# Rework of the expert (MoE) phase: per-tile expert weight staging, transposed hidden layer with fused bias, and earlier tail fills split over two DMA queues

A Trainium2 kernel in raw Bass, reviewed for correctness before it was run.

## The reference

~~~python
import numpy as np
import jax
import jax.numpy as jnp
def _softmax(x, axis=-1):
    return jax.nn.softmax(x, axis=axis)
def _gelu(x):
    return jax.nn.gelu(x, approximate=True)
def _silu(x):
    return jax.nn.silu(x)
def _sigmoid(x):
    return jax.nn.sigmoid(x)
def _layernorm(x, axis=-1, eps=1e-05):
    m = jnp.mean(x, axis=axis, keepdims=True)
    v = jnp.var(x, axis=axis, keepdims=True)
    return (x - m) / jnp.sqrt(v + eps)
def _scatter_add(tgt, idx, src, axis=0):
    return tgt.at[idx].add(src)
def _segment_sum(src, seg, n):
    return jax.ops.segment_sum(src, seg, n)
kernel_name = 'mk_audio_tower_d1_tok_audfeat512_r4_d1231c'
def setup_inputs(seed: int=0):
    np.random.seed(seed)
    _w = jnp.asarray
    def _rec_inputs():
        import jax
        import jax.numpy as jnp
        _rk = jax.random.key(seed)
        x = -0.000125008 + 0.999885 * jax.random.normal(jax.random.fold_in(_rk, 1), (32, 256, 128), jnp.float32)
        return x
    x = _rec_inputs()
    def _L0_tok_setup():
        import jax, jax.numpy as jnp
        import numpy as np
        OFFSETS = np.array([-2, -1, 0, 1, 2], dtype=np.int32)
        STRIDE = 1
        def _valid_window_indices(T):
            t = np.arange(0, T, STRIDE, dtype=np.int32)
            idx = t[:, None] + OFFSETS[None, :]
            valid = np.all((idx >= 0) & (idx < T), axis=1)
            return jnp.asarray(idx[valid])
        key = jax.random.key(seed)
        kx, kw = jax.random.split(key)
        B, T, F, K, U = (32, 512, 128, len(OFFSETS), 128)
        x = jax.random.normal(kx, (B, T, F), dtype=jnp.float32)
        W = jax.random.normal(kw, (K * F, U), dtype=jnp.float32) * (1.0 / np.sqrt(K * F))
        b = jnp.zeros((U,), dtype=jnp.float32)
        return {'x': x, 'W': W, 'b': b}
    _L0_tok_all = _L0_tok_setup()
    _L0_tok_in = {k: v for k, v in _L0_tok_all.items() if k in ('W', 'b')}
    del _L0_tok_all
    def _L0_attn_setup():
        import jax, jax.numpy as jnp
        import numpy as np
        EPS = 1e-05
        key = jax.random.key(seed)
        ks = jax.random.split(key, 5)
        B, T, D = (2, 1024, 128)
        x = jax.random.normal(ks[0], (B, T, D), dtype=jnp.float32)
        w_qkv = jax.random.normal(ks[1], (D, 3 * D), dtype=jnp.float32) * (1.0 / np.sqrt(D))
        w_out = jax.random.normal(ks[2], (D, D), dtype=jnp.float32) * (1.0 / np.sqrt(D))
        b_out = jnp.zeros((D,), dtype=jnp.float32)
        gamma = jnp.ones((D,), dtype=jnp.float32)
        beta = jnp.zeros((D,), dtype=jnp.float32)
        return {'x': x, 'w_qkv': w_qkv, 'w_out': w_out, 'b_out': b_out, 'gamma': gamma, 'beta': beta}
    _L0_attn_all = _L0_attn_setup()
    _L0_attn_in = {k: v for k, v in _L0_attn_all.items() if k in ('w_qkv', 'w_out', 'b_out', 'gamma', 'beta')}
    del _L0_attn_all
    def _L0_ffn_setup():
        import jax, jax.numpy as jnp
        import numpy as np
        B, S, H, E, F = (4, 512, 128, 8, 128)
        key = jax.random.key(seed)
        k = jax.random.split(key, 7)
        x = jax.random.normal(k[0], (B, S, H), dtype=jnp.float32)
        Wr = jax.random.normal(k[1], (H, E), dtype=jnp.float32) / np.sqrt(H)
        br = jnp.zeros((E,), dtype=jnp.float32)
        W1 = jax.random.normal(k[2], (E, H, F), dtype=jnp.float32) / np.sqrt(H)
        b1 = jnp.zeros((E, F), dtype=jnp.float32)
        W2 = jax.random.normal(k[3], (E, F, H), dtype=jnp.float32) / np.sqrt(F)
        b2 = jnp.zeros((E, H), dtype=jnp.float32)
        return {'x': x, 'Wr': Wr, 'br': br, 'W1': W1, 'b1': b1, 'W2': W2, 'b2': b2}
    _L0_ffn_all = _L0_ffn_setup()
    _L0_ffn_in = {k: v for k, v in _L0_ffn_all.items() if k in ('Wr', 'br', 'W1', 'b1', 'W2', 'b2')}
    del _L0_ffn_all
    return {'x': x, 'L0_tok_W': _L0_tok_in['W'], 'L0_tok_b': _L0_tok_in['b'], 'L0_attn_w_qkv': _L0_attn_in['w_qkv'], 'L0_attn_w_out': _L0_attn_in['w_out'], 'L0_attn_b_out': _L0_attn_in['b_out'], 'L0_attn_gamma': _L0_attn_in['gamma'], 'L0_attn_beta': _L0_attn_in['beta'], 'L0_ffn_Wr': _L0_ffn_in['Wr'], 'L0_ffn_br': _L0_ffn_in['br'], 'L0_ffn_W1': _L0_ffn_in['W1'], 'L0_ffn_b1': _L0_ffn_in['b1'], 'L0_ffn_W2': _L0_ffn_in['W2'], 'L0_ffn_b2': _L0_ffn_in['b2']}
def reference(x, L0_tok_W, L0_tok_b, L0_attn_w_qkv, L0_attn_w_out, L0_attn_b_out, L0_attn_gamma, L0_attn_beta, L0_ffn_Wr, L0_ffn_br, L0_ffn_W1, L0_ffn_b1, L0_ffn_W2, L0_ffn_b2):
    import jax
    import jax.numpy as jnp
    def _L0_tok_ref(x, W, b):
        import jax, jax.numpy as jnp
        import numpy as np
        OFFSETS = np.array([-2, -1, 0, 1, 2], dtype=np.int32)
        STRIDE = 1
        def _valid_window_indices(T):
            t = np.arange(0, T, STRIDE, dtype=np.int32)
            idx = t[:, None] + OFFSETS[None, :]
            valid = np.all((idx >= 0) & (idx < T), axis=1)
            return jnp.asarray(idx[valid])
        B, T, F = x.shape
        idx = _valid_window_indices(T)
        win = x[:, idx, :]
        Tp, K = idx.shape
        win = win.reshape(B, Tp, K * F)
        return jnp.einsum('btd,du->btu', win, W) + b
    def _L0_attn_ref(x, w_qkv, w_out, b_out, gamma, beta):
        import jax, jax.numpy as jnp
        import numpy as np
        EPS = 1e-05
        B, T, D = x.shape
        H = 8
        hd = D // H
        scale = 1.0 / jnp.sqrt(jnp.asarray(hd, x.dtype))
        residual = x
        mu = jnp.mean(x, axis=-1, keepdims=True)
        var = jnp.mean((x - mu) ** 2, axis=-1, keepdims=True)
        xn = (x - mu) / jnp.sqrt(var + EPS) * gamma + beta
        qkv = (xn @ w_qkv).reshape(B, T, 3, H, hd)
        q, k, v = (qkv[:, :, 0], qkv[:, :, 1], qkv[:, :, 2])
        attn = jnp.einsum('bthd,bshd->bhts', q, k) * scale
        causal = jnp.triu(jnp.ones((T, T), dtype=bool), k=1)
        attn = jnp.where(causal[None, None], -jnp.inf, attn)
        attn = jax.nn.softmax(attn, axis=-1)
        out = jnp.einsum('bhts,bshd->bthd', attn, v).reshape(B, T, D)
        out = out @ w_out + b_out
        return out + residual
    def _L0_ffn_ref(x, Wr, br, W1, b1, W2, b2):
        import jax, jax.numpy as jnp
        import numpy as np
        B, S, H, E, F = (4, 512, 128, 8, 128)
        b, s, h = x.shape
        xt = x.reshape(-1, h)
        logits = xt @ Wr + br
        probs = jax.nn.softmax(logits, axis=-1)
        G = jnp.max(probs, axis=-1)
        idx = jnp.argmax(probs, axis=-1)
        h1 = jax.nn.relu(jnp.einsum('nh,ehf->nef', xt, W1) + b1)
        eo = jnp.einsum('nef,efh->neh', h1, W2) + b2
        Eout = jnp.take_along_axis(eo, idx[:, None, None], axis=1)[:, 0, :]
        y = G[:, None] * Eout
        return y.reshape(b, s, h)
    h = _L0_tok_ref(x, L0_tok_W, L0_tok_b)
    h = h + _L0_attn_ref(_layernorm(h, axis=-1), L0_attn_w_qkv, L0_attn_w_out, L0_attn_b_out, L0_attn_gamma, L0_attn_beta)
    h = h + _L0_ffn_ref(_layernorm(h, axis=-1), L0_ffn_Wr, L0_ffn_br, L0_ffn_W1, L0_ffn_b1, L0_ffn_W2, L0_ffn_b2)
    return h
_drawn_inputs = setup_inputs
def setup_inputs(seed=0):
    import zlib
    import numpy as np
    out = dict(_drawn_inputs(seed))
    spreads = {'L0_tok_b': (0.0, 0.1),
     'L0_attn_b_out': (0.0, 0.1),
     'L0_attn_gamma': (1.0, 0.2),
     'L0_attn_beta': (0.0, 0.1),
     'L0_ffn_br': (0.0, 0.1),
     'L0_ffn_b1': (0.0, 0.569),
     'L0_ffn_b2': (0.0, 0.415)}
    factors = {}
    for name, (base, spread) in spreads.items():
        noise = np.random.default_rng([zlib.crc32(name.encode()), seed]).standard_normal(out[name].shape)
        drawn = base * np.exp(spread * noise) if base else spread * noise
        out[name] = jnp.asarray(drawn.astype(out[name].dtype))
    for name, factor in factors.items():
        out[name] = (out[name] * factor).astype(out[name].dtype)
    return out
~~~

## The kernel before

This version passed the check below.

Parts that the change does not touch are left out, as marked.

~~~python
from contextlib import ExitStack
import concourse.bass as bass
from concourse import mybir
F32 = mybir.dt.float32
BF16 = mybir.dt.bfloat16
I32 = mybir.dt.int32
ALU = mybir.AluOpType
ACT = mybir.ActivationFunctionType
AX = mybir.AxisListType
EPS = 1e-5
HEADS = 8
NEG = -1e30
UNROLL = 4
def build(nc, x, tok_w, tok_b, w_qkv, w_out, b_out, gamma, beta, w_r, b_r, w_1, b_1, w_2, b_2, out):
    NB, TIN, D = x.shape
    TAPS = tok_w.shape[0] // D
    T = TIN - TAPS + 1
    HALF = T // 2
    HD = D // HEADS
    E = w_r.shape[1]
    TOKENS = NB * T
    TRI = 3 * HALF
    REC = 2 * D + 2
    GATE, IDCOL = 2 * D, 2 * D + 1
    BIN = 64 * 128
    TILES = TOKENS // 128 + E - 1
    PAD_TILE = E * BIN // 128
    NO_TOKEN = 1 << 20
    PARTS = 3
    ROWS = 6 * HD
    STACKS = [(0, 0, 1, ((0, 2), (1, 2 * HD))), (1, 0, 3, ((0, 2), (1, HD))), (1, 2 * HD, 4, ((0, 2), (1, HD))),
              (0, 4 * HD, 0, ((2 * HD, 2), (1, HD))), (1, 4 * HD, 3, ((2 * HD, 2), (1, HD)))]
    MROWS = ROWS + PARTS
    LAST = 7
    assert TOKENS % 128 == 0 and T % 2 == 0 and TOKENS + 128 <= BIN and D == 128 and E == 8
    bins = nc.dram_tensor("bins", [E * BIN + 128, REC], F32, kind="Internal").ap()
    splits = nc.dram_tensor("splits", [2, 2 * PARTS, 128, T], BF16, kind="Internal").ap()
    with ExitStack() as ctx:
        def sb(name, shape, dt=F32):
            return ctx.enter_context(nc.sbuf_tensor(name, shape, dt))
        def sem(name):
            return ctx.enter_context(nc.semaphore(name))
        tok_w_sb = sb("tok_w_sb", [128, TAPS, D])
        w_qkv_sb = sb("w_qkv_sb", [128, 3 * D])
        w_out_sb = sb("w_out_sb", [128, D])
        gamma_sb = sb("gamma_sb", [128, 1])
        beta_sb = sb("beta_sb", [128, 1])
        tok_b_sb = sb("tok_b_sb", [128, D])
        b_out_sb = sb("b_out_sb", [1, D])
        w_r_sb = sb("w_r_sb", [128, D])
        b_r_sb = sb("b_r_sb", [128, E])
        lg = sb("lg", [128, 2, E])
        w_1_sb = sb("w_1_sb", [128, E * D])
        w_2_sb = sb("w_2_sb", [128, E * D])
        b_1_sb = sb("b_1_sb", [1, E * D])
        b_2_sb = sb("b_2_sb", [1, E * D])
        w_raw = sb("w_raw", [128, 2, D])
        w_q = sb("w_q", [128, D])
        w_k = sb("w_k", [128, D])
        w_v = sb("w_v", [128, D])
        gamma_q = sb("gamma_q", [128, 1])
        qk_bias = sb("qk_bias", [128, 2])
        v_bias = sb("v_bias", [128, 1])
        o_bias_row = sb("o_bias_row", [1, D])
        o_bias = sb("o_bias", [128, 2, D])
        ident = sb("ident", [128, 128])
        ident_bf = sb("ident_bf", [128, 128], BF16)
        causal = sb("causal", [128, 2, HALF], BF16)
# ... lines 69 to 96 left out
        Q = sb("Q", [128, 4, HEADS, T], BF16)
        K = sb("K", [128, 4, HEADS, T], BF16)
        V = sb("V", [128, 4, 2, HEADS, 32])
# ... lines 100 to 104 left out
        P = sb("P", [128, HEADS, TRI])
# ... lines 106 to 117 left out
        lexp = sb("lexp", [128, 2, 2, E])
        lsum = sb("lsum", [128, 2])
        hit = sb("hit", [128, 2, E])
        first = sb("first", [128, 2])
        onehot = sb("onehot", [128, 2, 2, E], BF16)
        pos = sb("pos", [128, 2, E])
        pos_own = sb("pos_own", [128, 2, E])
        slot_f = sb("slot_f", [128, 2])
        slot = sb("slot", [128, 4, 2], I32)
        RING = 8
        tile_in = sb("tile_in", [128, RING, REC])
        tT = sb("tT", [128, 2, 128])
        hid = sb("hid", [128, 2, D])
        hidT = sb("hidT", [128, 2, 128])
        y = sb("y", [128, 4, D])
        count = sb("count", [1, E])
        count_i = sb("count_i", [1, E], I32)
        tiles_i = sb("tiles_i", [1, E], I32)
        tiles_f = sb("tiles_f", [1, E])
        tiles_end = sb("tiles_end", [1, E])
        one_e = sb("one_e", [1, E])
        tile_no_i = sb("tile_no_i", [1, TILES], I32)
        tile_no = sb("tile_no", [1, TILES])
        passed = sb("passed", [1, TILES, E])
        skipped = sb("skipped", [1, TILES, E])
        expert_f = sb("expert_f", [1, TILES])
        start_f = sb("start_f", [1, TILES])
# ... lines 145 to 151 left out
        ps = ctx.enter_context(nc.psum_tensor("ps", [128, 8, 512], F32))
# ... lines 153 to 170 left out
        max_in = [sem(f"max_in{n}") for n in range(2)]
        trn_ps, exp_sb, sel_sb, av_ps = sem("trn_ps"), sem("exp_sb"), sem("sel_sb"), sem("av_ps")
        oT_sb, o_ps, rsum_sb, cn_sb = sem("oT_sb"), sem("o_ps"), sem("rsum_sb"), sem("cn_sb")
        cT_ps, cT_sb, proj_ps, h2_sb = sem("cT_ps"), sem("cT_sb"), sem("proj_ps"), sem("h2_sb")
        st2, mv2_sb, pool_var2, rstd2_sb, z3_sb = (sem(n) for n in ("st2", "mv2_sb", "pool_var2", "rstd2_sb", "z3_sb"))
        z3T_ps, z3T_sb, lg_ps, lg_sb = (sem(n) for n in ("z3T_ps", "z3T_sb", "lg_ps", "lg_sb"))
        lmax_sb, ldiff_sb, lexp_sb, lsum_sb, gate_sb = (sem(n) for n in ("lmax_sb", "ldiff_sb", "lexp_sb", "lsum_sb", "gate_sb"))
        hit_sb, first_sb, onehot_sb = sem("hit_sb"), sem("first_sb"), sem("onehot_sb")
        rank_ps, pos_sb, slots_moved, own_sb, slotf_sb, slot_sb = (sem(n) for n in ("rank_ps", "pos_sb", "slots_moved", "own_sb", "slotf_sb", "slot_sb"))
        id_sb, token_moved = sem("id_sb"), sem("token_moved")
        scattered = [sem(f"scattered{n}") for n in range(4)]
        s_plan = sem("s_plan")
        passed_waits = sem("passed_waits")
        s_plan2 = sem("s_plan2")
        s_ptail = sem("s_ptail")
        pad_in = sem("pad_in")
        tail_in = sem("tail_in")
        t_in = [sem(f"t_in{n}") for n in range(RING)]
        tT_ps, tT_sb, hid_ps, hid_sb, hidT_ps, hidT_sb, y_ps, y_sb = (
            sem(n) for n in ("tT_ps", "tT_sb", "hid_ps", "hid_sb", "hidT_ps", "hidT_sb", "y_ps", "y_sb"))
        y_out = [sem(f"y_out{n}") for n in range(4)]
        class Row:
            def __init__(self, k, r, unroll=UNROLL):
                self.k, self.r, self.unroll = k, r, unroll
                self.n = unroll * k + r
                self.ap = bass.ds(self.n, 1)
            def lag(self, d):
                return Row(self.k, self.r - d, self.unroll)
            def live(self, rows=NB):
                return not isinstance(self.k, int) or 0 <= self.n < rows
        def wait_apart(eng):
            eng.sem_inc(passed_waits, 1)
        def wait(eng, s, b, per=1, upto=None, rows=NB):
            upto = per if upto is None else upto
            if isinstance(b.k, int):
                n, upto = (b.n, upto) if b.n < rows else (rows - 1, per)
                if per * n + upto > 0:
                    eng.wait_ge(s, per * n + upto)
            else:
                eng.wait_ge(s, b.k * (per * b.unroll) + (per * b.r + upto))
                if eng is nc.sync:
                    wait_apart(eng)
        def wait_dma(eng, ring, b, dmas=1, rows=NB):
            m = len(ring)
            if isinstance(b.k, int):
                if b.n >= 0:
                    eng.wait_ge(ring[b.n % m], 16 * dmas * (b.n // m + 1))
            else:
                eng.wait_ge(ring[b.r % m], b.k * (16 * dmas * b.unroll // m) + 16 * dmas * (b.r // m + 1))
                if eng is nc.sync:
                    wait_apart(eng)
        def split(c, n):
            return parts[:, c, 2 - n:4 + n:1 + 2 * n, :]
        def bass_diag(a):
            return bass.AP(a.tensor, a.offset, [list(a.ap[0]), [T, 2], [1, HALF]])
        def pipeline(eng, step):
            start = LAST + 3
            loops = (NB - 2 - start) // UNROLL
# ... lines 229 to 233 left out
            for i in range(start + loops * UNROLL, NB + LAST):
                step(Row(0, i))
        def pipeline_b(eng, step, upto, lag=0):
            start = RING
            loops = (TILES - start) // RING
            for t in range(start):
                if t >= lag:
                    step(Row(0, t - lag, RING))
            with eng.Fori(0, loops) as k:
                for j in range(RING):
                    step(Row(k, start + j - lag, RING))
            for t in range(start + loops * RING, TILES + upto):
                step(Row(0, t - lag, RING))
        block = ctx.enter_context(nc.Block())
        @block.sync
        def _(sp):
            for dst, src in (
                (tok_w_sb[:], tok_w.rearrange("(k f) u -> f k u", k=TAPS)),
                (tok_b_sb[:], tok_b.rearrange("(a u) -> a u", a=1).partition_broadcast(128)),
                (w_qkv_sb[:], w_qkv),
                (gamma_sb[:], gamma.rearrange("(p a) -> p a", a=1)),
                (beta_sb[:], beta.rearrange("(p a) -> p a", a=1)),
                (w_out_sb[:], w_out),
                (b_out_sb[:], b_out.rearrange("(a u) -> a u", a=1)),
                (w_r_sb[:, 0:E], w_r),
                (b_r_sb[:], b_r.rearrange("(a u) -> a u", a=1).partition_broadcast(128)),
            ):
                sp.dma_start(dst, src).then_inc(loads, 16)
            def load_x(b):
                wait(sp, xT_ps, b.lag(4))
                sp.dma_start(xt[:, b.r % 4, :, :], x[b.n].rearrange("(c p) f -> p c f", p=128)).then_inc(x_in[b.r % 4], 16)
            load_x(Row(0, 0))
            load_x(Row(0, 1))
            sp.wait_ge(s_const, 1)
            sp.dma_start(bins[E * BIN:E * BIN + 128, :], blank[:]).then_inc(pad_in, 16)
            def step(i):
                b = i.lag(-2)
# ... lines 271 to 273 left out
                if b.live():
                    d = b.r % 2
                    wait(sp, part3, b)
                    wait_dma(sp, stack_in, b.lag(2), dmas=len(STACKS))
                    sp.dma_start(splits[d].rearrange("s p t -> p s t"), parts[:, d]).then_inc(split_out[d], 16)
                b = i.lag(3)
                if b.live():
                    wait(sp, nmT_sb, b)
                    wait(sp, trn_ps, b.lag(4), per=HEADS)
                    sp.dma_start(Q[ROWS:MROWS, b.r % 4], nmaxT[:, b.r % 2, :]).then_inc(max_in[b.r % 2], 16)
                b = i.lag(1)
                if b.live():
                    d, c = b.r % 2, b.r % 4
                    wait_dma(sp, split_out, b)
                    wait(sp, trn_ps, b.lag(4), per=HEADS)
                    for operand, first_row, where, which in STACKS:
                        rows = bass.AP(splits.tensor, splits[d, where].offset,
                                       [[step * HEADS * T, n] for step, n in which] + [[1, HEADS * T]])
                        last_row = first_row + which[0][1] * which[1][1]
                        sp.dma_start((Q, K)[operand][first_row:last_row, c].rearrange("p h t -> p (h t)"),
                                     rows).then_inc(stack_in[d], 16)
                if isinstance(i.k, int) and i.n == 2:
                    for dst, src in (
                        (w_1_sb[:].rearrange("p (e f) -> p e f", e=E), w_1.rearrange("e h f -> h e f")),
                        (w_2_sb[:].rearrange("p (e f) -> p e f", e=E), w_2.rearrange("e h f -> h e f")),
                        (b_1_sb[:], b_1.rearrange("(a e) f -> a (e f)", a=1)),
                        (b_2_sb[:], b_2.rearrange("(a e) f -> a (e f)", a=1)),
                    ):
                        sp.dma_start(dst, src).then_inc(loads, 16)
            pipeline(sp, step)
            sp.wait_ge(s_plan, 1)
            for n in range(4):
                sp.wait_ge(scattered[n], 16 * 2 * NB // 4)
            for e in range(E):
                end = sp.value_load(tail_i[0:1, e:e + 1], min_val=e * BIN, max_val=e * BIN + TOKENS)
                sp.dma_start(bins[bass.ds(end, 128), :], blank[:]).then_inc(tail_in, 16)
            sp.wait_ge(tail_in, 16 * E)
            sp.wait_ge(pad_in, 16)
            def step_b(t):
                b = t.lag(RING)
                if not (isinstance(b.k, int) and b.n < 0):
                    wait_dma(sp, y_out, b, rows=TILES)
                row = sp.value_load(row_i[0:1, bass.ds(t.n, 1)], min_val=0, max_val=PAD_TILE)
                sp.dma_start(tile_in[:, t.r % RING, :], bins[bass.ds(row * 128, 128), :]).then_inc(t_in[t.r % RING], 16)
            pipeline_b(sp, step_b, upto=0)
            for n in range(4):
                sp.wait_ge(y_out[n], 16 * len(range(n, TILES, 4)))
        @block.gpsimd
        def _(pool):
            g = nc.gpsimd
            chain = [0]
# ... lines 325 to 358 left out
            def keep_causal(b, hd):
                wait(pool, exp_sb, b, per=HEADS, upto=hd + 1)
                wait_apart(pool)
                v = P[0:HALF, hd, :]
# ... lines 363 to 365 left out
            def norm_factors(b):
# ... lines 367 to 373 left out
                g.tensor_scalar(var_e[0:HALF, 2:4], mv[0:HALF, c, :, 1], 1.0 + EPS, EPS * EPS, ALU.mult,
                                ALU.add).then_inc(pool_var, 1)
                wait(pool, pool_var, b)
                g.tensor_tensor(rstd[0:HALF, c, :], var_e[0:HALF], neg_half[0:HALF], ALU.pow).then_inc(pool_rstd, 1)
                wait(pool, pool_rstd, b)
                g.tensor_tensor(neg_mr[0:HALF], neg_m[0:HALF], rstd[0:HALF, c, 0:2], ALU.mult)
                g.tensor_scalar(one_r[0:HALF], rstd[0:HALF, c, 0:2], 1.0, 1.0, ALU.mult, ALU.add).then_inc(pool_sc, 1)
            def add_bias(b):
                wait(pool, base_part, b, per=2)
                g.tensor_tensor(base[0:HALF, b.ap, :, :].rearrange("p a c u -> p (a c u)"),
                                base_h[0:HALF].rearrange("p c u -> p (c u)"),
                                o_bias[0:HALF].rearrange("p c u -> p (c u)"), ALU.add).then_inc(base_sb, 1)
            def norm_factor2(b):
                c = b.r % 2
                wait(pool, mv2_sb, b)
                wait(pool, z3_sb, b.lag(2), per=2)
                wait_apart(pool)
                g.tensor_scalar(var2_e[0:HALF], mv2[0:HALF, c, :, 1], 1.0, EPS, ALU.mult, ALU.add).then_inc(pool_var2, 1)
                wait(pool, pool_var2, b)
                g.tensor_tensor(rstd2[0:HALF, c, :], var2_e[0:HALF], neg_half[0:HALF, 0:2], ALU.pow).then_inc(rstd2_sb, 1)
# ... lines 394 to 431 left out
        def _(act):
# ... lines 433 to 441 left out
            def zT_copy(b):
                wait(act, zT_ps, b)
                wait(act, v_ps, b.lag(2))
                a.copy(zT[:, b.r % 2, :], ps[:, M1, 0:T]).then_inc(zT_sb, 1)
            def qk_copy(b):
                c = b.r % 2
                wait(act, qk_ps, b)
                wait(act, rest1, b.lag(2))
                for n in range(2):
                    a.activation(qk[:, c, n, :], ps[:, M1, n * T:(n + 1) * T], ACT.Identity,
                                 bias=qk_bias[:, n:n + 1]).then_inc(qk_sb, 1)
                wait(act, qk_sb, b, per=2)
                wait_dma(act, split_out, b.lag(2))
                a.copy(split(c, 0), qk[:, c]).then_inc(part1, 1)
            def second_parts(b):
                wait(act, rest1, b)
                a.copy(split(b.r % 2, 1), rest[:, b.r % 2]).then_inc(part2, 1)
            def v_copy(b):
                wait(act, v_ps, b)
# ... lines 461 to 463 left out
            def nmaxT_copy(b):
                wait(act, nmT_ps, b)
                wait_dma(act, max_in, b.lag(2))
                a.copy(nmaxT[:, b.r % 2, :], ps[0:PARTS * HEADS, MID, 0:T // 2 + 0].bitcast(BF16)[:, 0:T]).then_inc(nmT_sb, 1)
            def oT_copy(b):
                wait(act, av_ps, b, per=HEADS)
                wait(act, o_ps, b.lag(1))
                a.copy(oT[:], ps[:, AV, 0:2 * T].rearrange("p (c t) -> p c t", c=2)).then_inc(oT_sb, 1)
            def cT_copy(b):
                wait(act, cT_ps, b)
                wait(act, proj_ps, b.lag(2))
                a.copy(cT[:, b.r % 2, :], ps[:, M0, 0:T]).then_inc(cT_sb, 1)
            def z3T_copy(b):
                wait(act, z3T_ps, b)
                wait(act, lg_ps, b.lag(2))
                a.copy(z3T[:, b.r % 2, :], ps[:, M0, 0:T]).then_inc(z3T_sb, 1)
            def residual(b):
                c = b.r % 2
# ... lines 482 to 511 left out
                            zT_copy(i)
                    if hd == 7 and i.live():
                        qk_copy(i)
                    if b.live():
                        exp_scores(b, hd)
                    if hd == 0 and i.lag(1).live():
                        second_parts(i.lag(1))
                    if hd == 5 and i.live():
                        residual(i)
                    if hd == 6 and r.live():
                        logit_exp(r)
            pipeline(act, step)
            def step_b(t):
                if t.live(TILES):
                    wait(act, tT_ps, t, rows=TILES)
                    wait(act, hid_ps, t.lag(2), rows=TILES)
                    a.copy(tT[:, t.r % 2, :], ps[:, 0 + t.r % 2, 0:128]).then_inc(tT_sb, 1)
                b = t.lag(1)
                if b.live(TILES):
                    wait(act, hid_ps, b, rows=TILES)
                    wait(act, hidT_ps, b.lag(2), rows=TILES)
                    a.activation(hid[:, b.r % 2, :], ps[:, 2 + b.r % 2, 0:D], ACT.Relu).then_inc(hid_sb, 1)
                b = t.lag(2)
                if b.live(TILES):
                    wait(act, hidT_ps, b, rows=TILES)
                    wait(act, y_ps, b.lag(2), rows=TILES)
                    a.copy(hidT[:, b.r % 2, :], ps[:, 4 + b.r % 2, 0:128]).then_inc(hidT_sb, 1)
            pipeline_b(act, step_b, upto=2)
        @block.vector
        def _(dve):
            v = nc.vector
            dve.wait_ge(loads, 16 * 9)
            for n in range(2):
                v.tensor_copy(w_raw[:, n, :].rearrange("p (d h) -> p d h", h=HEADS),
                              w_qkv_sb[:, n * D:(n + 1) * D].rearrange("p (h d) -> p d h", h=HEADS)).then_inc(s_setup_pe, 1)
            scale = float(HD) ** -0.5
            v.tensor_scalar(gamma_q[:], gamma_sb[:], scale, None, ALU.mult).then_inc(s_setup_pe, 1)
            dve.wait_ge(s_setup_pe, 3)
            v.tensor_scalar(w_q[:], w_raw[:, 0, :], gamma_q[:, 0:1], None, ALU.mult)
            v.tensor_scalar(w_k[:], w_raw[:, 1, :], gamma_sb[:, 0:1], None, ALU.mult)
# ... lines 552 to 556 left out
            dve.wait_ge(s_ptail, 2)
            v.tensor_tensor(o_bias_row[:], ps[0:1, 5, 0:D], b_out_sb[:], ALU.add).then_inc(s_setup_pe, 1)
            dve.wait_ge(s_ptail, 3)
            v.tensor_copy(o_bias[:, 0, :], ps[:, 4, 0:D])
            v.tensor_copy(o_bias[:, 1, :], ps[:, 4, 0:D]).then_inc(s_setup, 1)
            dve.wait_ge(s_const, 1)
            def row_max(b, hd):
                wait(dve, nat_ps, b, per=HEADS, upto=hd + 1)
                v.tensor_reduce(nmax3[0:HALF, b.r % 2, hd, :],
                                ps[0:HALF, NAT + hd % 2, 0:TRI].rearrange("p (c s) -> p c s", c=3),
                                AX.X, ALU.max, negate=True).then_inc(max_sb, 1)
            def negate_max(b):
                c = b.r % 2
                wait(dve, max_sb, b, per=HEADS)
                v.tensor_copy(nmax[0:HALF, 0, :], nmax3[0:HALF, c, :, 0])
                v.tensor_tensor(nmax[0:HALF, 1, :], nmax3[0:HALF, c, :, 1], nmax3[0:HALF, c, :, 2], ALU.min).then_inc(nm_sb, 1)
            def max_part0(b):
                wait(dve, nm_sb, b)
# ... lines 575 to 595 left out
            def tokens(b):
                wait(dve, conv_ps, b)
                wait(dve, base_part, b.lag(2), per=2)
                v.tensor_tensor(h[0:HALF, b.r % 2], ps[0:HALF, M1, 0:2 * D].rearrange("p (c u) -> p c u", c=2),
                                tok_b_sb[0:HALF, None, :].to_broadcast([HALF, 2, D]), ALU.add).then_inc(h_sb, 1)
            def token_stats(b):
                wait(dve, h_sb, b)
# ... lines 603 to 610 left out
            def normalise(b, n):
# ... lines 612 to 615 left out
                v.tensor_scalar(z[0:HALF, c, n], h[0:HALF, c, n], mv[0:HALF, c, n, 0:1],
                                rstd[0:HALF, c, 2 + n:3 + n], ALU.subtract, ALU.mult).then_inc(z_sb, 1)
            def prob_sums(b):
                wait(dve, o_ps, b)
# ... lines 620 to 643 left out
            def normalise2(b):
                c = b.r % 2
                wait(dve, rstd2_sb, b)
                for n in range(2):
                    v.tensor_scalar(rec[0:HALF, b.r % 4, n, 0:D], rec[0:HALF, b.r % 4, n, D:2 * D], mv2[0:HALF, c, n, 0:1],
                                    rstd2[0:HALF, c, n:n + 1], ALU.subtract, ALU.mult).then_inc(z3_sb, 1)
            def logit_bias(b):
                wait(dve, lg_ps, b)
                v.tensor_tensor(lg[0:HALF], ps[0:HALF, M1, 0:2 * D].rearrange("p (c u) -> p c u", c=2)[:, :, 0:E],
                                b_r_sb[0:HALF, None, :].to_broadcast([HALF, 2, E]), ALU.add).then_inc(lg_sb, 1)
            def logit_max(b):
                wait(dve, lg_sb, b)
# ... lines 656 to 661 left out
            def hits(b):
                wait(dve, ldiff_sb, b)
                v.scalar_tensor_tensor(hit[0:HALF], ldiff[0:HALF, b.r % 2], 0.0,
                                       rank_weight[0:HALF, None, :].to_broadcast([HALF, 2, E]),
                                       ALU.is_equal, ALU.mult).then_inc(hit_sb, 1)
            def first_hit(b):
                wait(dve, hit_sb, b)
                v.tensor_reduce(first[0:HALF], hit[0:HALF], AX.X, ALU.max).then_inc(first_sb, 1)
            def one_expert(b):
                wait(dve, first_sb, b)
# ... lines 672 to 674 left out
            def record_id(b):
                v.tensor_copy(rec[0:HALF, b.r % 4, :, IDCOL].bitcast(I32), token[0:HALF]).then_inc(id_sb, 1)
                v.tensor_scalar(token[0:HALF], token[0:HALF], float(T), None, ALU.add).then_inc(token_moved, 1)
            def exp_sum(b):
                wait(dve, lexp_sb, b)
                v.tensor_reduce(lsum[0:HALF], lexp[0:HALF, b.r % 2], AX.X, ALU.add).then_inc(lsum_sb, 1)
            def record_gate(b):
                wait(dve, lsum_sb, b)
                v.reciprocal(rec[0:HALF, b.r % 4, :, GATE], lsum[0:HALF]).then_inc(gate_sb, 1)
            def positions(b):
                wait(dve, rank_ps, b)
                wait(dve, slots_moved, b.lag(1))
                v.tensor_tensor(pos[0:HALF], ps[0:HALF, MID, 0:2 * E].rearrange("p (c e) -> p c e", e=E),
                                next_slot[0:HALF, None, :].to_broadcast([HALF, 2, E]), ALU.add).then_inc(pos_sb, 1)
            def own_position(b):
                wait(dve, pos_sb, b)
                v.tensor_tensor(next_slot[0:HALF], ps[0:HALF, MID, 2 * E:3 * E], next_slot[0:HALF], ALU.add).then_inc(slots_moved, 1)
                v.tensor_tensor(pos_own[0:HALF], pos[0:HALF], onehot[0:HALF, b.r % 2], ALU.mult).then_inc(own_sb, 1)
            def slot_sum(b):
                wait(dve, own_sb, b)
                v.tensor_reduce(slot_f[0:HALF], pos_own[0:HALF], AX.X, ALU.add).then_inc(slotf_sb, 1)
            def slot_number(b):
                wait(dve, slotf_sb, b)
# ... lines 698 to 709 left out
                turn((row_max, n, 4), (prob_sums, u), (logit_bias, r), (divide, u), (logit_max, r), (normalise, i, 0),
                     (logit_diff, r), (normalise, i, 1))
                turn((row_max, n, 5), (hits, r), (record_id, r))
                turn((first_hit, r), (row_max, n, 6), (one_expert, r), (exp_sum, r))
                turn((residual, u), (row_max, n, 7), (record_gate, r), (residual_stats, u), (first_rest, i), (residual_moments, u))
            pipeline(dve, step)
            chain = [0]
            def link(ins):
                chain[0] += 1
                ins.then_inc(s_plan2, 1)
                dve.wait_ge(s_plan2, chain[0])
            dve.wait_ge(slots_moved, NB)
            v.tensor_copy(tail_i[:], next_slot[0:1])
            link(v.tensor_tensor(count[:], next_slot[0:1], bin_start[0:1], ALU.subtract))
            link(v.tensor_scalar(count[:], count[:], 127.0, None, ALU.add))
            link(v.tensor_copy(count_i[:], count[:]))
            link(v.tensor_scalar(tiles_i[:], count_i[:], 7, None, ALU.logical_shift_right))
            link(v.tensor_copy(tiles_f[:], tiles_i[:]))
            link(v.tensor_tensor_scan(tiles_end[:], one_e[:], tiles_f[:], 0.0, ALU.mult, ALU.add))
            link(v.tensor_tensor(passed[:], tiles_end[:, None, :].to_broadcast([1, TILES, E]),
                                 tile_no[:, :, None].to_broadcast([1, TILES, E]), ALU.is_le))
            link(v.tensor_reduce(expert_f[:], passed[:], AX.X, ALU.add))
            link(v.tensor_tensor(skipped[:], passed[:], tiles_f[:, None, :].to_broadcast([1, TILES, E]), ALU.mult))
            link(v.tensor_reduce(start_f[:], skipped[:], AX.X, ALU.add))
            link(v.tensor_tensor(row_f[:], tile_no[:], start_f[:], ALU.subtract))
            link(v.tensor_scalar(row_a[:], expert_f[:], float(BIN // 128), None, ALU.mult))
            link(v.tensor_tensor(row_b[:], row_a[:], row_f[:], ALU.add))
            link(v.tensor_scalar(row_a[:], row_b[:], float(PAD_TILE), None, ALU.min))
            link(v.tensor_scalar(expert_c[:], expert_f[:], float(E - 1), float(D), ALU.min, ALU.mult))
            link(v.tensor_copy(row_i[:], row_a[:]))
            v.tensor_copy(expert_i[:], expert_c[:]).then_inc(s_plan, 1)
            def step_b(t):
                wait(dve, y_ps, t, rows=TILES)
                b = t.lag(4)
                if not (isinstance(b.k, int) and b.n < 0):
                    wait_dma(dve, y_out, b, rows=TILES)
                v.scalar_tensor_tensor(y[:, t.r % 4, :], ps[:, 6 + t.r % 2, 0:D], tile_in[:, t.r % RING, GATE:GATE + 1],
                                       tile_in[:, t.r % RING, D:2 * D], ALU.mult, ALU.add).then_inc(y_sb, 1)
            pipeline_b(dve, step_b, upto=3, lag=3)
        @block.tensor
        def _(pe):
            mm, tp = nc.tensor.matmul, nc.tensor.transpose
            pe.wait_ge(loads, 16 * 9)
            pe.wait_ge(s_setup_pe, 3)
            pe.wait_ge(s_const, 1)
            mm(ps[:, 4, 0:1], w_raw[:, 0, :], beta_sb[:], start=True, stop=True)
            mm(ps[:, 4, 1:2], w_raw[:, 1, :], beta_sb[:], start=True, stop=True)
            mm(ps[:, 4, 2:3], w_qkv_sb[:, 2 * D:3 * D], beta_sb[:], start=True, stop=True).then_inc(s_ptail, 1)
            pe.wait_ge(s_setup_pe, 4)
            mm(ps[0:1, 5, 0:D], v_bias[:], w_out_sb[:], start=True, stop=True).then_inc(s_ptail, 1)
            pe.wait_ge(s_setup_pe, 5)
            mm(ps[:, 4, 0:D], ones_row[:], o_bias_row[:], start=True, stop=True).then_inc(s_ptail, 1)
            pe.wait_ge(s_setup, 1)
            def x_transpose(b):
# ... lines 764 to 796 left out
            def scores(b, hd):
                if hd == 0:
                    wait_dma(pe, stack_in, b, dmas=len(STACKS))
                c, bank = b.r % 4, NAT + hd % 2
                wait(pe, max_sb, b, per=HEADS, upto=hd - 1)
                mm(ps[0:HALF, bank, 0:HALF], Q[0:ROWS, c, hd, 0:HALF], K[0:ROWS, c, hd, 0:HALF], start=True, stop=False,
                   skip_group_check=True)
                mm(ps[0:HALF, bank, HALF:TRI], Q[0:ROWS, c, hd, HALF:T], K[0:ROWS, c, hd, :], start=False, stop=False,
                   skip_group_check=True)
                mm(bass_diag(ps[0:HALF, bank, 0:TRI]), ident_bf[0:HALF, 0:HALF], causal[0:HALF], start=False, stop=True,
                   skip_group_check=True).then_inc(nat_ps, 1)
            def scores_T(b, hd):
                if hd == 0:
                    wait_dma(pe, max_in, b)
                c, bank = b.r % 4, TRN + hd % 2
                wait(pe, exp_sb, b, per=HEADS, upto=hd - 1)
                mm(ps[0:HALF, bank, 0:T], K[0:MROWS, c, hd, 0:HALF], Q[0:MROWS, c, hd, :], start=True, stop=True,
                   skip_group_check=True)
                mm(ps[0:HALF, bank, T:TRI], K[0:MROWS, c, hd, HALF:T], Q[0:MROWS, c, hd, HALF:T], start=False, stop=True,
                   skip_group_check=True).then_inc(trn_ps, 1)
            def values(b, hd):
                if hd == 0:
                    wait(pe, oT_sb, b.lag(1))
                    wait(pe, v_sb, b)
                wait(pe, sel_sb, b, per=HEADS, upto=hd + 1)
                c, s, j = b.r % 4, hd // 4, 32 * (hd % 4)
                mm(ps[j:j + 32, AV, s * T:(s + 1) * T], V[0:HALF, c, 0, hd, :], P[0:HALF, hd, 0:T], start=True, stop=False,
                   skip_group_check=True)
                mm(ps[j:j + 32, AV, s * T + HALF:(s + 1) * T], V[0:HALF, c, 1, hd, :], P[0:HALF, hd, T:TRI],
                   start=False, stop=True, skip_group_check=True).then_inc(av_ps, 1)
            def max_transpose(b):
                wait(pe, nmp3, b)
# ... lines 829 to 915 left out
                    elif b.live():
                        values(b, hd - 2)
                    if hd == 5 and i.live():
                        z_transpose(i)
                    if hd == 6:
                        if i.live():
                            project_qk(i)
                        if u.live():
                            project_out(u)
                    if hd == 7 and r.live():
                        ranks(r)
            pipeline(pe, step)
            pe.wait_ge(s_plan, 1)
            pe.wait_ge(loads, 16 * 13)
            def step_b(t):
                if t.live(TILES):
                    wait_dma(pe, t_in, t, rows=TILES)
                    wait(pe, tT_sb, t.lag(2), rows=TILES)
                    tp(ps[:, 0 + t.r % 2, 0:128], tile_in[:, t.r % RING, 0:D], ident[:]).then_inc(tT_ps, 1)
                b = t.lag(1)
                if b.live(TILES):
                    c = b.r % 2
                    e = pe.value_load(expert_i[0:1, bass.ds(b.n, 1)], min_val=0, max_val=(E - 1) * D)
                    wait(pe, tT_sb, b, rows=TILES)
                    wait(pe, hid_sb, b.lag(2), rows=TILES)
                    mm(ps[:, 2 + c, 0:D], tT[:, c, :], w_1_sb[:, bass.ds(e, D)], start=True, stop=False)
                    mm(ps[:, 2 + c, 0:D], ones_row[:], b_1_sb[:, bass.ds(e, D)], start=False, stop=True).then_inc(hid_ps, 1)
                b = t.lag(2)
                if b.live(TILES):
                    c = b.r % 2
                    wait(pe, hid_sb, b, rows=TILES)
                    wait(pe, hidT_sb, b.lag(2), rows=TILES)
                    tp(ps[:, 4 + c, 0:128], hid[:, c, :], ident[:]).then_inc(hidT_ps, 1)
                b = t.lag(3)
                if b.live(TILES):
                    c = b.r % 2
                    e = pe.value_load(expert_i[0:1, bass.ds(b.n, 1)], min_val=0, max_val=(E - 1) * D)
                    wait(pe, hidT_sb, b, rows=TILES)
                    wait(pe, y_sb, b.lag(2), rows=TILES)
                    mm(ps[:, 6 + c, 0:D], hidT[:, c, :], w_2_sb[:, bass.ds(e, D)], start=True, stop=False)
                    mm(ps[:, 6 + c, 0:D], ones_row[:], b_2_sb[:, bass.ds(e, D)], start=False, stop=True).then_inc(y_ps, 1)
            pipeline_b(pe, step_b, upto=3)
_INS = ["x", "L0_tok_W", "L0_tok_b", "L0_attn_w_qkv", "L0_attn_w_out", "L0_attn_b_out", "L0_attn_gamma", "L0_attn_beta",
        "L0_ffn_Wr", "L0_ffn_br", "L0_ffn_W1", "L0_ffn_b1", "L0_ffn_W2", "L0_ffn_b2"]
def kernel(**inputs):
    import numpy as _np
    import concourse.bacc as _bacc
    from concourse import mybir as _mybir
    from concourse.bass_utils import run_bass_kernel_spmd as _run
    nc = _bacc.Bacc("TRN2", target_bir_lowering=False, num_devices=1)
    arrays, args = {}, []
    for name in _INS:
        a = _np.ascontiguousarray(inputs[name])
        arrays[f"in_{name}_dram"] = a
        args.append(nc.dram_tensor(f"in_{name}_dram", a.shape, _mybir.dt.from_np(a.dtype), kind="ExternalInput").ap())
# ... lines 971 to 973 left out
    args.append(nc.dram_tensor("out_0_dram", shape, _mybir.dt.float32, kind="ExternalOutput").ap())
# ... lines 975 to 978 left out
~~~

## The change

The change shortens the expert phase. The first layer now produces the hidden activations already transposed, so ScalarE applies bias and ReLU in one pass and the PE transpose between the two layers goes away. VectorE copies the chosen expert's W1, W2 and b1 column into a four-deep ring, and adds b2 from a broadcast table, so the tensor engine needs neither register loads nor bias matmuls. The blank tail fills start as soon as the final slot counters are known and are shared by the SP and ACT queues, overlapping the rest of the plan and the last scatters.

~~~diff
--- before.py
+++ after.py
@@ -49,12 +49,11 @@
         b_out_sb = sb("b_out_sb", [1, D])
         w_r_sb = sb("w_r_sb", [128, D])
         b_r_sb = sb("b_r_sb", [128, E])
         lg = sb("lg", [128, 2, E])
-        w_1_sb = sb("w_1_sb", [128, E * D])
-        w_2_sb = sb("w_2_sb", [128, E * D])
-        b_1_sb = sb("b_1_sb", [1, E * D])
-        b_2_sb = sb("b_2_sb", [1, E * D])
+        W_COLS = 2 * D + 1
+        experts = sb("experts", [128, E, W_COLS])
+        b_2_sb = sb("b_2_sb", [128, E, D])
         w_raw = sb("w_raw", [128, 2, D])
         w_q = sb("w_q", [128, D])
         w_k = sb("w_k", [128, D])
         w_v = sb("w_v", [128, D])
@@ -126,10 +125,12 @@
         slot = sb("slot", [128, 4, 2], I32)
         RING = 8
         tile_in = sb("tile_in", [128, RING, REC])
         tT = sb("tT", [128, 2, 128])
-        hid = sb("hid", [128, 2, D])
+        b_1_rows = sb("b_1_rows", [E, D])
+        expert = sb("expert", [128, 4, W_COLS])
         hidT = sb("hidT", [128, 2, 128])
+        y_part = sb("y_part", [128, 2, D])
         y = sb("y", [128, 4, D])
         count = sb("count", [1, E])
         count_i = sb("count_i", [1, E], I32)
         tiles_i = sb("tiles_i", [1, E], I32)
@@ -179,16 +180,18 @@
         rank_ps, pos_sb, slots_moved, own_sb, slotf_sb, slot_sb = (sem(n) for n in ("rank_ps", "pos_sb", "slots_moved", "own_sb", "slotf_sb", "slot_sb"))
         id_sb, token_moved = sem("id_sb"), sem("token_moved")
         scattered = [sem(f"scattered{n}") for n in range(4)]
         s_plan = sem("s_plan")
+        s_tail = sem("s_tail")
+        b1T_ps, b1T_sb, expert_sb, y_half = sem("b1T_ps"), sem("b1T_sb"), sem("expert_sb"), sem("y_half")
         passed_waits = sem("passed_waits")
         s_plan2 = sem("s_plan2")
         s_ptail = sem("s_ptail")
         pad_in = sem("pad_in")
         tail_in = sem("tail_in")
         t_in = [sem(f"t_in{n}") for n in range(RING)]
-        tT_ps, tT_sb, hid_ps, hid_sb, hidT_ps, hidT_sb, y_ps, y_sb = (
-            sem(n) for n in ("tT_ps", "tT_sb", "hid_ps", "hid_sb", "hidT_ps", "hidT_sb", "y_ps", "y_sb"))
+        tT_ps, tT_sb, hid_ps, hid_sb, y_ps, y_sb = (
+            sem(n) for n in ("tT_ps", "tT_sb", "hid_ps", "hid_sb", "y_ps", "y_sb"))
         y_out = [sem(f"y_out{n}") for n in range(4)]
         class Row:
             def __init__(self, k, r, unroll=UNROLL):
                 self.k, self.r, self.unroll = k, r, unroll
@@ -243,8 +246,13 @@
                 for j in range(RING):
                     step(Row(k, start + j - lag, RING))
             for t in range(start + loops * RING, TILES + upto):
                 step(Row(0, t - lag, RING))
+        def fill_tails(eng, first):
+            eng.wait_ge(s_tail, 1)
+            for e in range(first, E, 2):
+                end = eng.value_load(tail_i[0:1, e:e + 1], min_val=e * BIN, max_val=e * BIN + TOKENS)
+                eng.dma_start(bins[bass.ds(end, 128), :], blank[:]).then_inc(tail_in, 16)
         block = ctx.enter_context(nc.Block())
         @block.sync
         def _(sp):
             for dst, src in (
@@ -293,23 +301,21 @@
                         sp.dma_start((Q, K)[operand][first_row:last_row, c].rearrange("p h t -> p (h t)"),
                                      rows).then_inc(stack_in[d], 16)
                 if isinstance(i.k, int) and i.n == 2:
                     for dst, src in (
-                        (w_1_sb[:].rearrange("p (e f) -> p e f", e=E), w_1.rearrange("e h f -> h e f")),
-                        (w_2_sb[:].rearrange("p (e f) -> p e f", e=E), w_2.rearrange("e h f -> h e f")),
-                        (b_1_sb[:], b_1.rearrange("(a e) f -> a (e f)", a=1)),
-                        (b_2_sb[:], b_2.rearrange("(a e) f -> a (e f)", a=1)),
+                        (experts[:, :, 0:D], w_1.rearrange("e h f -> h e f")),
+                        (experts[:, :, D:2 * D], w_2.rearrange("e h f -> h e f")),
+                        (b_1_rows[:], b_1),
+                        (b_2_sb[:], b_2.rearrange("(a e) f -> a e f", a=1).partition_broadcast(128)),
                     ):
                         sp.dma_start(dst, src).then_inc(loads, 16)
             pipeline(sp, step)
-            sp.wait_ge(s_plan, 1)
+            fill_tails(sp, 0)
             for n in range(4):
                 sp.wait_ge(scattered[n], 16 * 2 * NB // 4)
-            for e in range(E):
-                end = sp.value_load(tail_i[0:1, e:e + 1], min_val=e * BIN, max_val=e * BIN + TOKENS)
-                sp.dma_start(bins[bass.ds(end, 128), :], blank[:]).then_inc(tail_in, 16)
             sp.wait_ge(tail_in, 16 * E)
             sp.wait_ge(pad_in, 16)
+            sp.wait_ge(s_plan, 1)
             def step_b(t):
                 b = t.lag(RING)
                 if not (isinstance(b.k, int) and b.n < 0):
                     wait_dma(sp, y_out, b, rows=TILES)
@@ -520,24 +526,22 @@
                         residual(i)
                     if hd == 6 and r.live():
                         logit_exp(r)
             pipeline(act, step)
+            fill_tails(act, 1)
+            act.wait_ge(b1T_sb, 1)
             def step_b(t):
                 if t.live(TILES):
                     wait(act, tT_ps, t, rows=TILES)
                     wait(act, hid_ps, t.lag(2), rows=TILES)
                     a.copy(tT[:, t.r % 2, :], ps[:, 0 + t.r % 2, 0:128]).then_inc(tT_sb, 1)
                 b = t.lag(1)
                 if b.live(TILES):
                     wait(act, hid_ps, b, rows=TILES)
-                    wait(act, hidT_ps, b.lag(2), rows=TILES)
-                    a.activation(hid[:, b.r % 2, :], ps[:, 2 + b.r % 2, 0:D], ACT.Relu).then_inc(hid_sb, 1)
-                b = t.lag(2)
-                if b.live(TILES):
-                    wait(act, hidT_ps, b, rows=TILES)
                     wait(act, y_ps, b.lag(2), rows=TILES)
-                    a.copy(hidT[:, b.r % 2, :], ps[:, 4 + b.r % 2, 0:128]).then_inc(hidT_sb, 1)
-            pipeline_b(act, step_b, upto=2)
+                    a.activation(hidT[:, b.r % 2, :], ps[:, 2 + b.r % 2, 0:128], ACT.Relu,
+                                 bias=expert[:, b.r % 4, 2 * D:W_COLS]).then_inc(hid_sb, 1)
+            pipeline_b(act, step_b, upto=1)
         @block.vector
         def _(dve):
             v = nc.vector
             dve.wait_ge(loads, 16 * 9)
@@ -718,9 +722,11 @@
                 chain[0] += 1
                 ins.then_inc(s_plan2, 1)
                 dve.wait_ge(s_plan2, chain[0])
             dve.wait_ge(slots_moved, NB)
-            v.tensor_copy(tail_i[:], next_slot[0:1])
+            v.tensor_copy(tail_i[:], next_slot[0:1]).then_inc(s_tail, 1)
+            dve.wait_ge(b1T_ps, 1)
+            v.tensor_copy(experts[:, :, 2 * D], ps[:, 0, 0:E]).then_inc(b1T_sb, 1)
             link(v.tensor_tensor(count[:], next_slot[0:1], bin_start[0:1], ALU.subtract))
             link(v.tensor_scalar(count[:], count[:], 127.0, None, ALU.add))
             link(v.tensor_copy(count_i[:], count[:]))
             link(v.tensor_scalar(tiles_i[:], count_i[:], 7, None, ALU.logical_shift_right))
@@ -734,19 +740,33 @@
             link(v.tensor_tensor(row_f[:], tile_no[:], start_f[:], ALU.subtract))
             link(v.tensor_scalar(row_a[:], expert_f[:], float(BIN // 128), None, ALU.mult))
             link(v.tensor_tensor(row_b[:], row_a[:], row_f[:], ALU.add))
             link(v.tensor_scalar(row_a[:], row_b[:], float(PAD_TILE), None, ALU.min))
-            link(v.tensor_scalar(expert_c[:], expert_f[:], float(E - 1), float(D), ALU.min, ALU.mult))
+            link(v.tensor_scalar(expert_c[:], expert_f[:], float(E - 1), None, ALU.min))
             link(v.tensor_copy(row_i[:], row_a[:]))
             v.tensor_copy(expert_i[:], expert_c[:]).then_inc(s_plan, 1)
+            dve.wait_ge(s_plan, 1)
+            dve.wait_ge(b1T_sb, 1)
             def step_b(t):
-                wait(dve, y_ps, t, rows=TILES)
-                b = t.lag(4)
-                if not (isinstance(b.k, int) and b.n < 0):
-                    wait_dma(dve, y_out, b, rows=TILES)
-                v.scalar_tensor_tensor(y[:, t.r % 4, :], ps[:, 6 + t.r % 2, 0:D], tile_in[:, t.r % RING, GATE:GATE + 1],
-                                       tile_in[:, t.r % RING, D:2 * D], ALU.mult, ALU.add).then_inc(y_sb, 1)
-            pipeline_b(dve, step_b, upto=3, lag=3)
+                if t.live(TILES):
+                    e = dve.value_load(expert_i[0:1, bass.ds(t.n, 1)], min_val=0, max_val=E - 1)
+                    wait(dve, y_ps, t.lag(4), rows=TILES)
+                    v.tensor_copy(expert[:, t.r % 4, :], experts[:, bass.ds(e, 1), :].rearrange("p a c -> p (a c)")).then_inc(expert_sb, 1)
+                b = t.lag(2)
+                if b.live(TILES):
+                    e = dve.value_load(expert_i[0:1, bass.ds(b.n, 1)], min_val=0, max_val=E - 1)
+                    wait(dve, y_ps, b, rows=TILES)
+                    v.tensor_tensor(y_part[:, b.r % 2, :], ps[:, 6 + b.r % 2, 0:D],
+                                    b_2_sb[:, bass.ds(e, 1), :].rearrange("p a c -> p (a c)"), ALU.add).then_inc(y_half, 1)
+                b = t.lag(3)
+                if b.live(TILES):
+                    wait(dve, y_half, b, rows=TILES)
+                    u = b.lag(4)
+                    if not (isinstance(u.k, int) and u.n < 0):
+                        wait_dma(dve, y_out, u, rows=TILES)
+                    v.scalar_tensor_tensor(y[:, b.r % 4, :], y_part[:, b.r % 2, :], tile_in[:, b.r % RING, GATE:GATE + 1],
+                                           tile_in[:, b.r % RING, D:2 * D], ALU.mult, ALU.add).then_inc(y_sb, 1)
+            pipeline_b(dve, step_b, upto=3)
         @block.tensor
         def _(pe):
             mm, tp = nc.tensor.matmul, nc.tensor.transpose
             pe.wait_ge(loads, 16 * 9)
@@ -924,38 +944,29 @@
                             project_out(u)
                     if hd == 7 and r.live():
                         ranks(r)
             pipeline(pe, step)
-            pe.wait_ge(s_plan, 1)
             pe.wait_ge(loads, 16 * 13)
+            tp(ps[:, 0, 0:E], b_1_rows[:], ident[0:E, 0:E]).then_inc(b1T_ps, 1)
             def step_b(t):
                 if t.live(TILES):
                     wait_dma(pe, t_in, t, rows=TILES)
                     wait(pe, tT_sb, t.lag(2), rows=TILES)
                     tp(ps[:, 0 + t.r % 2, 0:128], tile_in[:, t.r % RING, 0:D], ident[:]).then_inc(tT_ps, 1)
                 b = t.lag(1)
                 if b.live(TILES):
                     c = b.r % 2
-                    e = pe.value_load(expert_i[0:1, bass.ds(b.n, 1)], min_val=0, max_val=(E - 1) * D)
+                    wait(pe, expert_sb, b, rows=TILES)
                     wait(pe, tT_sb, b, rows=TILES)
                     wait(pe, hid_sb, b.lag(2), rows=TILES)
-                    mm(ps[:, 2 + c, 0:D], tT[:, c, :], w_1_sb[:, bass.ds(e, D)], start=True, stop=False)
-                    mm(ps[:, 2 + c, 0:D], ones_row[:], b_1_sb[:, bass.ds(e, D)], start=False, stop=True).then_inc(hid_ps, 1)
+                    mm(ps[:, 2 + c, 0:128], expert[:, b.r % 4, 0:D], tT[:, c, :], start=True, stop=True).then_inc(hid_ps, 1)
                 b = t.lag(2)
                 if b.live(TILES):
                     c = b.r % 2
                     wait(pe, hid_sb, b, rows=TILES)
-                    wait(pe, hidT_sb, b.lag(2), rows=TILES)
-                    tp(ps[:, 4 + c, 0:128], hid[:, c, :], ident[:]).then_inc(hidT_ps, 1)
-                b = t.lag(3)
-                if b.live(TILES):
-                    c = b.r % 2
-                    e = pe.value_load(expert_i[0:1, bass.ds(b.n, 1)], min_val=0, max_val=(E - 1) * D)
-                    wait(pe, hidT_sb, b, rows=TILES)
-                    wait(pe, y_sb, b.lag(2), rows=TILES)
-                    mm(ps[:, 6 + c, 0:D], hidT[:, c, :], w_2_sb[:, bass.ds(e, D)], start=True, stop=False)
-                    mm(ps[:, 6 + c, 0:D], ones_row[:], b_2_sb[:, bass.ds(e, D)], start=False, stop=True).then_inc(y_ps, 1)
-            pipeline_b(pe, step_b, upto=3)
+                    wait(pe, y_half, b.lag(2), rows=TILES)
+                    mm(ps[:, 6 + c, 0:D], hidT[:, c, :], expert[:, b.r % 4, D:2 * D], start=True, stop=True).then_inc(y_ps, 1)
+            pipeline_b(pe, step_b, upto=2)
 _INS = ["x", "L0_tok_W", "L0_tok_b", "L0_attn_w_qkv", "L0_attn_w_out", "L0_attn_b_out", "L0_attn_gamma", "L0_attn_beta",
         "L0_ffn_Wr", "L0_ffn_br", "L0_ffn_W1", "L0_ffn_b1", "L0_ffn_W2", "L0_ffn_b2"]
 def kernel(**inputs):
     import numpy as _np
~~~

## The check

The check is the build for the chip, then a run in the instruction-level simulator with its race detector on. The run must end, and the outputs must be finite and agree with the reference within bounds. The ways it can end:

A. it passes
B. a data race: two accesses to the same memory (SBUF, PSUM or DRAM) that nothing orders, a PSUM bank conflict among them
C. a semaphore race: a wait that different increments can meet, or an increment or clear that is not ordered with a wait and can change what the wait sees
D. deadlock or hang: instructions wait on each other for ever, whether the build finds the cycle, the simulator stops, or the run times out
E. NaN or inf turns up in an output or on the way
F. wrong values: finite, but they differ from the reference by more than the check allows
G. a read of memory that was never written or still holds another tile's data, or an access out of bounds
H. the build refuses the kernel: no space, an operand or instruction that the hardware rules do not allow, or a check of the builder such as low-precision accumulation
I. the chip stops the program with an error

## The review, before the run

**Early write to PSUM bank 0 (least trusted).** PE no longer waits on `s_plan` before `tp(ps[:, 0, 0:E], b_1_rows[:], ident[0:E, 0:E])`. Any phase-A reader of bank 0 must therefore already be ordered before PE's last phase-A instruction.
- That instruction is `ranks` of row 31. By the visible names it follows `onehot_sb`, hence the DVE read of M1 (`logit_bias`) and the ACT read of M0 (`z3T_copy`).
- NAT, TRN and AV readers precede it through `max_sb`, `exp_sb`/`sel_sb` and `oT_sb`.
- Only MID is read after `ranks`, by `positions` and `own_position`. A race needs MID to be bank 0. The constants are not shown, but this looks unlikely.

**Bank 0 afterwards.** DVE reads it after `b1T_ps`. Tile 0's transpose waits on `t_in`, which SP issues only after `s_plan`. DVE increments `s_plan` after that copy in program order. The old version relied on the same engine order for `tail_i`.

**Tail fills against scatters in `bins`.** `fill_tails` runs before `sp.wait_ge(scattered[n], ...)`, so fills and scatters may overlap in time.
- Scatters for expert e write slots below its final `next_slot`. The fill writes `[end, end+128)`.
- `end + 128 <= e*BIN + 8064 + 128 = (e+1)*BIN`, so the bins do not meet.
- Only a detector that takes a scatter as touching all of `bins` would object.
- SP waits for `tail_in` at 16·8 (four DMAs from each queue), every `scattered`, `pad_in` and `s_plan` before any tile read.

**Loads.** There are still 9 + 4 DMAs. PE waits for 16·13 and then increments `b1T_ps`. DVE waits for that, which orders its reads of `experts` and `b_2_sb`. The bias column is covered by `dve.wait_ge(b1T_sb, 1)`.

**Rings in phase B (TILES = 70; 8 prologue trips, 7×8 looped, then the tail).**
- `expert`, 4 slots: the rewrite for t waits for `y_ps` of t−4, which follows both matmuls and, through `hid_sb`, the ACT bias read.
- `tT`: ACT waits for `hid_ps` of t−2. `hidT`: ACT waits for `y_ps` of b−2.
- Banks 2/3: PE waits for `hid_sb` of b−2. Banks 6/7: PE waits for `y_half` of b−2, incremented by the only PSUM reader.
- `y_part`, 2 slots: the read waits on `y_half`. The rewrite two tiles later follows that read on the same in-order engine, as `hit` and `lsum` already do.
- `y`: waits for `y_out` of b−4. In the loop the lag-7 row has r = 1+j, so the count `32k + 16*(r//4+1)` is right.
- `tile_in`: reload still waits for `y_out` of t−8.

**Deadlock.** At PE step t, `expert_sb` for t−1 comes from DVE step t−1. Before that, DVE needs `y_ps` of t−4 from PE step t−2. `hid_sb` of t−2 comes from ACT step t−1 and `y_half` of t−4 from DVE step t−2. Every dependency points backwards. `upto` of 1, 2 and 3 drains ACT, PE and DVE to tile 69.

**Layout and values.** `expert[:, ., 0:D]` as lhsT against `tT` gives [f, token], so b1 is a per-partition bias. The [8,128] transpose gives [f, e], matching `experts[:, :, 2 * D]`. `hidT` against W2 gives [token, h], and b2, gate and residual follow. `expert_c` drops its factor D because `ds(e, 1)` indexes the expert axis. All 257 columns are written before they are copied.

**Rules and space.** Each DVE operation has at most one PSUM tensor input, as the Trainium skill's PSUM page requires. SBUF grows by about 560 bytes per partition, and semaphores by three. Sequencer register loads and dynamic slices already occur on other engines.

Chances: A 75%, B 13%, C 2%, D 3%, E 0.5%, F 2%, G 1%, H 3%, I 0.5%.
Forecast: A

## The result

The version failed with a data race.

~~~text
RaceCondition: Single-core race (core 0)
WRITE(y_part) without proper synchronization with prior op READ(y_part) which is DVE instruction #1542, but this WRITE is only synchronized with DVE instructions through #1540.
Prior Instruction I-5211 : DVE TensorScalarPtr wait:S[y_half]>=1 out=[dt.float32@y_set:[[512, 128], [1, 128]]] in=[dt.float32@y_part_set:[[256, 128], [1, 128]], dt.float32@tile_in_set+256:[[2064, 128], [1, 1]], dt.float32@tile_in_set+128:[[2064, 128], [1, 128]]] op0=AluOpType.mult reverse0=False op1=AluOpType.add reverse1=False apply_transpose=False is_tensor_scalar_addr=False is_scalar_tensor_tensor=True is_tensor_tensor_scan=False negate_second_output=False  update:S[y_sb]++1
Current Instruction I-5239 : DVE TensorTensor out=[dt.float32@y_part_set:[[256, 128], [1, 128]]] in=[dt.float32@ps_set+3072:[[4096, 128], [1, 128]], dt.float32@b_2_sb_set:R[DVE_tmp_5244][[1024, 128], [1, 128]]] op=AluOpType.add  update:S[y_half]++1
~~~

## The repair

A later version passed the same check. Against the failing version:

~~~diff
--- before.py
+++ after.py
@@ -749,18 +749,19 @@
             def step_b(t):
                 if t.live(TILES):
                     e = dve.value_load(expert_i[0:1, bass.ds(t.n, 1)], min_val=0, max_val=E - 1)
                     wait(dve, y_ps, t.lag(4), rows=TILES)
                     v.tensor_copy(expert[:, t.r % 4, :], experts[:, bass.ds(e, 1), :].rearrange("p a c -> p (a c)")).then_inc(expert_sb, 1)
                 b = t.lag(2)
                 if b.live(TILES):
                     e = dve.value_load(expert_i[0:1, bass.ds(b.n, 1)], min_val=0, max_val=E - 1)
                     wait(dve, y_ps, b, rows=TILES)
+                    wait(dve, y_sb, b.lag(2), rows=TILES)
                     v.tensor_tensor(y_part[:, b.r % 2, :], ps[:, 6 + b.r % 2, 0:D],
                                     b_2_sb[:, bass.ds(e, 1), :].rearrange("p a c -> p (a c)"), ALU.add).then_inc(y_half, 1)
                 b = t.lag(3)
                 if b.live(TILES):
                     wait(dve, y_half, b, rows=TILES)
                     u = b.lag(4)
                     if not (isinstance(u.k, int) and u.n < 0):
                         wait_dma(dve, y_out, u, rows=TILES)
                     v.scalar_tensor_tensor(y[:, b.r % 4, :], y_part[:, b.r % 2, :], tile_in[:, b.r % RING, GATE:GATE + 1],
@@ -941,18 +942,19 @@
                         if i.live():
                             project_qk(i)
                         if u.live():
                             project_out(u)
                     if hd == 7 and r.live():
                         ranks(r)
             pipeline(pe, step)
             pe.wait_ge(loads, 16 * 13)
             tp(ps[:, 0, 0:E], b_1_rows[:], ident[0:E, 0:E]).then_inc(b1T_ps, 1)
+            pe.wait_ge(b1T_sb, 1)
             def step_b(t):
                 if t.live(TILES):
                     wait_dma(pe, t_in, t, rows=TILES)
                     wait(pe, tT_sb, t.lag(2), rows=TILES)
                     tp(ps[:, 0 + t.r % 2, 0:128], tile_in[:, t.r % RING, 0:D], ident[:]).then_inc(tT_ps, 1)
                 b = t.lag(1)
                 if b.live(TILES):
                     c = b.r % 2
                     wait(pe, expert_sb, b, rows=TILES)
~~~

## Which parts matter

Each of these was run through the same check:

- only the part of the repair at lines 758 to 758 (from `v.tensor_tensor(y_part[:, b.r % 2, :], ps[:, 6 + b.r % 2, 0:D],`) of the failing version: passed the check
- only the part of the repair at lines 950 to 950 (from `def step_b(t):`) of the failing version: failed with a data race, as before

## Why

The fault is in the new two-slot buffer `y_part` on VectorE, which did not exist before. `y_part[:, b.r % 2, :]` is written by `v.tensor_tensor(y_part[:, b.r % 2, :], ps[:, 6 + b.r % 2, 0:D],`, which increments `y_half`. It is read by the `scalar_tensor_tensor` for the same tile one step later, which increments `y_sb`. No semaphore makes the write for tile b wait for the read of tile b−2, which uses the same slot.

**Order of events, first case.** The prologue runs steps 0 to 7, and each step issues the copy for tile t, the add for t−2 and the combine for t−3, where those tiles exist.

- Step 3: copy of tile 3, add of tile 1, combine of tile 0, which reads slot 0.
- Step 4: copy of tile 4, add of tile 2, which writes slot 0.

The tool's prior instruction waits for `S[y_half]>=1` and updates `y_sb`, so it is the combine of tile 0. The current instruction reads `ps_set+3072`, which is 6·512 and so bank 6, an even tile. It writes `y_part` at slot 0. The next write of slot 0 is the add of tile 2.

**What the add of tile 2 is known to follow.** Its one wait is `wait(dve, y_ps, b, rows=TILES)`, met by PE's second matmul for tile 2.

- That matmul waits for `y_half` of tile 0. The increment comes from the add of tile 0, not from the combine that reads `y_part`.
- In the same PE step, earlier in PE order, the first matmul for tile 3 waited for `expert_sb` of tile 3, the copy in DVE step 3.

The chain therefore reaches back to DVE's copy of tile 3 and no further. Counting the three operations of step 3, the copy, the add of tile 1 and the combine of tile 0 fit #1540, #1541 and #1542. The message says exactly that the write is synchronised only through #1540 and the read is #1542. The mapping of numbers to operations is inferred from their spacing and is not printed.

**How the change removed the protection.** The old PE code had `wait(pe, y_sb, b.lag(2), rows=TILES)` before the second-layer matmul. A `y_ps` for tile b then implied that the combine of b−2 had finished. The new line `wait(pe, y_half, b.lag(2), rows=TILES)` is enough for reusing PSUM banks 6 and 7, because the add is now their only reader. It no longer tells DVE that the combine of b−2 has finished. The wait on `y_out` stands in front of a later combine and concerns four tiles back, so it comes too late for `y_part`.

**The repair.** The line `wait(dve, y_sb, b.lag(2), rows=TILES)` before the add makes DVE wait for the combine's own increment. For tile 2 it is `y_sb >= 1`, which the combine of tile 0 supplies. For tiles 0 and 1 the computed count is not positive, so no wait is emitted. The combine stands earlier in DVE order, so the wait cannot deadlock. It is a real ordering on the reading instruction's completion, so it cures the race under the checker's model. Run alone, this part passed.

`pe.wait_ge(b1T_sb, 1)` has nothing to do with this failure. Run alone, it failed with a data race as before, and the version without it passed. Bank 0 is already ordered through `s_plan` and `t_in`.

A third `y_part` slot, or waiting for `y_sb` on PE again, was not run. What the added wait costs in time is not shown either.

## On a chip

Nothing shown proves harm on a chip. The Trainium skill's VectorE page measures stale reads for an unsynchronised read after a write, and says that the per-operation drain is not a visibility fence, but it gives no result for a write after a read. The code puts the expert copy between the two operations for tiles 2 to 67 and no VectorE tensor operation between them for tiles 68 and 69, so damage is neither shown nor ruled out.

## The review in hindsight

The step that went wrong is the line on `y_part`: "The rewrite two tiles later follows that read on the same in-order engine, as `hit` and `lsum` already do." It took program order on DVE as enough.

The printed lines do not bear out the precedent for `hit`. Its one reader in them, `first_hit`, increments `first_sb`, and `one_expert` does `wait(dve, first_sb, b)`. DVE has therefore observed that this read finished before a later `hits` overwrites the buffer. The operands of `one_expert` are left out, so whether it reads `hit` too is not shown. The code also guards other same-engine pairs by semaphore, for example `wait(dve, y_half, b, rows=TILES)` in the very block under review and every `link(...)` in the plan.

Asking which semaphore the combine increments, and who waits for it, would have shown the gap. It increments `y_sb`, and the diff deletes PE's `wait(pe, y_sb, b.lag(2), rows=TILES)` in favour of `y_half`. The review checked that `y_half` guards banks 6 and 7, which is right, but did not ask what else the old wait had been ordering.

The least trust went to the early transpose into bank 0. With that code unchanged, the version with the `y_part` wait passed.

## What to carry to other kernels

When one operation is split in two with a new buffer between them, work out the reuse of that buffer separately from the PSUM bank that the split was made for. Trace the write for tile n back to the increment of the last instruction that read the slot, on each engine that reads it; an increment by an earlier instruction on the same engine does not cover a later one. When a wait is moved to an earlier semaphore, list everything the old wait ordered transitively. Same-engine program order did not satisfy this check for a write after a read.
